# A change to a kernel

A Trainium2 kernel in Tile. Each change is traced through the code before it is run; then its result is given, and at the end why.

## The inputs

The reference program's inputs, by name, type and shape:

~~~text
L0_attn_x: float32 [8, 512, 128]
L0_attn_Wq: float32 [128, 128]
L0_attn_Wk: float32 [128, 128]
L0_attn_Wv: float32 [128, 1024]
L0_attn_Wo: float32 [1024, 128]
L0_ffn_w_gate: float32 [128, 8]
L0_ffn_c_fc: float32 [8, 128, 384]
L0_ffn_c_proj: float32 [8, 192, 128]
L1_attn_Wq: float32 [128, 128]
L1_attn_Wk: float32 [128, 128]
L1_attn_Wv: float32 [128, 128]
L1_attn_Wb: float32 [4, 128]
L1_attn_Wdec: float32 [4, 128]
L1_attn_Wmix: float32 [4, 128]
L1_attn_mix_bias: float32 [4]
L1_attn_wq_conv: float32 [128, 4]
L1_attn_wk_conv: float32 [128, 4]
L1_attn_wv_conv: float32 [128, 4]
L1_attn_onorm_w: float32 [32]
L1_attn_Wo: float32 [128, 128]
L1_ffn_wqkv: float32 [2, 128, 1536]
L1_ffn_q_scale: float32 [2, 64]
L1_ffn_k_scale: float32 [2, 64]
L1_ffn_wo: float32 [2, 512, 128]
L1_ffn_ln_g: float32 [2, 128]
L1_ffn_ln_b: float32 [2, 128]
L1_ffn_w1: float32 [2, 128, 682]
L1_ffn_b1: float32 [2, 682]
L1_ffn_w2: float32 [2, 341, 128]
L1_ffn_b2: float32 [2, 128]
~~~

## The kernel

This version passes the check below. Parts that the changes do not touch are left out, as marked.

~~~python
from contextlib import ExitStack
import numpy as np
import concourse.bass as bass
import concourse.tile as tile
# ... lines 5 to 10 stand in the diff
AX = mybir.AxisListType
PSUM = bass.MemoryType.PSUM
DRAM = bass.MemoryType.DRAM
P = 128
B, T, D = 8, 512, 128
N = B * T
NT = N // P
TPB = T // P
NEG = -1.0e30
def bc(ap, axis, n):
    u = ap.unsqueeze(axis)
    shape = list(u.shape)
    shape[axis] = n
    return u.to_broadcast(shape)
def strided(ap, dims):
    return bass.AP(tensor=ap.tensor, offset=ap.offset, ap=[list(ap.ap[0])] + [list(d) for d in dims])
class Consts:
    def __init__(self, nc, pool):
        self.ident = pool.tile([P, P], F32, name="ident")
        make_identity(nc, self.ident)
        self.ones = pool.tile([P, P], F32, name="ones")
        nc.vector.memset(self.ones, 1.0)
def rsqrt(nc, pool, v, tag):
    r = pool.tile(list(v.shape), F32, name=f"rsq_{tag}", tag=f"rsq{len(v.shape)}")
    h = pool.tile(list(v.shape), F32, name=f"rsh_{tag}", tag=f"rsh{len(v.shape)}")
    nc.scalar.activation(r, v, AF.Sqrt)
    nc.vector.reciprocal(r, r)
    nc.vector.tensor_tensor(h, r, r, ALU.mult)
    nc.vector.tensor_tensor(h, h, v, ALU.mult)
    nc.vector.tensor_scalar(h, h, -0.5, 1.5, ALU.mult, ALU.add)
    nc.vector.tensor_tensor(v, r, h, ALU.mult)
def layernorm_tokens(nc, pool, src, dst, tiles, tag):
    n = len(tiles)
    t0 = tiles[0]
    st = pool.tile([P, n, nc.vector.BN_STATS_DIM], F32, name=f"lnst_{tag}", tag="lnst")
    mv = pool.tile([P, n, 2], F32, name=f"lnmv_{tag}", tag="lnmv")
    for k, t in enumerate(tiles):
        nc.vector.bn_stats(st[:, k, :], src[:, t, :])
        nc.vector.bn_aggr(mv[:, k, :], st[:, k, :])
    rs = pool.tile([P, n], F32, name=f"lnrs_{tag}", tag="lnrs")
    nc.vector.tensor_scalar(rs, mv[:, :, 1], 1e-5, None, ALU.add)
    rsqrt(nc, pool, rs, tag)
    for k, t in enumerate(tiles):
        nc.vector.tensor_scalar(dst[:, t, :], src[:, t, :], mv[:, k, 0:1], rs[:, k : k + 1], ALU.subtract, ALU.mult)
def moe_route(nc, pool, psum, cst, xn, xnT, w_gate, tab):
# ... lines 56 to 63 left out
    mx = pool.tile([P, NT], F32, name="r_mx")
# ... lines 65 to 68 left out
    sm = pool.tile([P, NT], F32, name="r_sm")
# ... lines 70 to 92 left out
    before = pool.tile([P, P], F32, name="before")
# ... lines 94 to 102 left out
    cnt = pool.tile([P, NT, E], F32, name="r_cnt")
    nc.vector.tensor_copy(cnt, cnt_ps)
    inc = pool.tile([P, NT, E], F32, name="r_inc")
    for e in range(E):
        nc.vector.tensor_tensor_scan(inc[:, :, e], cst.ones[:, 0:NT], cnt[:, :, e], 0.0, ALU.mult, ALU.add)
    pos = pool.tile([P, NT, E], F32, name="r_pos")
    nc.vector.tensor_tensor(pos, inc, cnt, ALU.subtract)
    nc.vector.tensor_tensor(pos, pos, pre_ps, ALU.add)
    valid = pool.tile([P, NT, E], F32, name="r_valid")
    nc.vector.tensor_scalar(valid, pos, float(CAP), None, ALU.is_lt)
# ... lines 113 to 117 left out
    nc.vector.tensor_tensor(pos, pos, bc(base, 1, NT), ALU.add)
    wts, gidx = [], []
    for k in range(2):
        nc.vector.tensor_scalar(msk, rank, float(k), None, ALU.is_equal)
        wk = pool.tile([P, NT], F32, name=f"r_w{k}")
        sl = pool.tile([P, NT], F32, name=f"r_slot{k}")
        vl = pool.tile([P, NT], F32, name=f"r_vl{k}")
        for src, dst in ((p, wk), (pos, sl), (valid, vl)):
            nc.vector.tensor_tensor(tmp, msk, src, ALU.mult)
            nc.vector.tensor_reduce(dst, tmp, AX.X, ALU.add)
        off = pool.tile([P, NT], F32, name=f"r_off{k}")
        nc.vector.tensor_scalar(off, vl, -65536.0, 65536.0, ALU.mult, ALU.add)
        nc.vector.tensor_tensor(off, off, sl, ALU.add)
        si = pool.tile([P, NT], I32, name=f"r_si{k}")
        nc.vector.tensor_copy(si, off)
        nc.vector.tensor_tensor(sl, sl, vl, ALU.mult)
        gi = pool.tile([P, NT], I32, name=f"r_gi{k}")
        nc.vector.tensor_copy(gi, sl)
        wts.append(wk)
        gidx.append(gi)
        for t in range(NT):
            nc.gpsimd.indirect_dma_start(
                out=tab[:],
                out_offset=bass.IndirectOffsetOnAxis(ap=si[:, t : t + 1], axis=0),
                in_=xn[:, t, :],
                in_offset=None,
                bounds_check=E * CAP - 1,
# ... lines 145 to 152 stand in the diff
        tp = psum.tile([P, 4, P], F32, name=f"xe_ps{e}", tag="w")
        for t in range(4):
            nc.tensor.transpose(tp[:, t, :], xe[:, t, :], cst.ident)
        xeT = pool.tile([P, 512], F32, name=f"xeT{e}", tag="xeT")
        nc.scalar.copy(xeT, tp.rearrange("p t d -> p (t d)"))
# ... lines 158 to 176 stand in the diff
def moe_combine(nc, pool, tab2, wts, gidx, gate, groups):
    for q in groups:
        for t in range(4 * q, 4 * q + 4):
            gs = []
            for k in range(2):
                g = pool.tile([P, P], F32, name=f"g{k}_{t}", tag=f"g{k}")
                nc.gpsimd.indirect_dma_start(
                    out=g,
                    out_offset=None,
                    in_=tab2[:],
                    in_offset=bass.IndirectOffsetOnAxis(ap=gidx[k][:, t : t + 1], axis=0),
                )
                gs.append(g)
            nc.vector.tensor_scalar(gate[:, t, :], gs[0], wts[0][:, t : t + 1], None, ALU.mult)
            nc.vector.scalar_tensor_tensor(
                gate[:, t, :], gs[1], wts[1][:, t : t + 1], gate[:, t, :], ALU.mult, ALU.add
            )
# ... lines 194 to 218 stand in the diff
            out=self.mask[:, 384:512],
            in_=self.mask[:, 384:512],
            compare_op=ALU.is_ge,
            fill=NEG,
            base=0,
# ... lines 224 to 301 stand in the diff
                    self.mask[:, 512 - w : 512],
                    1.0,
# ... lines 304 to 347 stand in the diff
            cT = self.cx.tile([P, 8, P], F32, name=f"cT{b}_{t}", tag="cT", bufs=2)
            for hf in range(2):
                ps = psum.tile([P, 4, P], F32, name=f"cT_ps{b}_{t}_{hf}", tag="w")
                for c4 in range(4):
                    cc = 4 * hf + c4
                    nc.tensor.transpose(ps[:, c4, :], ctx[:, t, cc * P : (cc + 1) * P], cst.ident)
                nc.scalar.copy(cT[:, 4 * hf : 4 * hf + 4, :], ps)
            for cc in range(8):
# ... lines 356 to 385 stand in the diff
        wp = ctx.enter_context(tc.tile_pool(name="l0w", bufs=1))
# ... lines 387 to 396 stand in the diff
        tab2 = dram.tile([4096, D], F32, name="tab2")
        for k in range(8):
# ... lines 399 to 431 stand in the diff
        self.w = wp.tile([P, 4, 392], F32, name="d_w")
        small = wp.tile([8, P], F32, name="d_small")
        nc.sync.dma_start(out=small[0:4, :], in_=a["L1_attn_Wb"])
        nc.sync.dma_start(out=small[4:8, :], in_=a["L1_attn_Wmix"])
        ps = psum.tile([P, 4, P], F32, name="dw_ps", tag="w")
        nc.tensor.transpose(ps[:, 0, 0:8], small, cst.ident[0:8, 0:8])
        nc.vector.tensor_copy(self.w[:, 3, 384:392], ps[:, 0, 0:8])
        wdec = wp.tile([4, P], F32, name="d_wdec")
        nc.sync.dma_start(out=wdec, in_=a["L1_attn_Wdec"])
        ps = psum.tile([P, 4, P], F32, name="dd_ps", tag="w")
        nc.tensor.transpose(ps[:, 0, 0:4], wdec, cst.ident[0:4, 0:4])
        self.wdec = wp.tile([P, 4, 32], F32, name="d_wdecT")
        nc.vector.tensor_copy(self.wdec, bc(ps[:, 0, 0:4], 2, 32))
        self.mixb = wp.tile([1, 4], F32, name="d_mixb")
        nc.sync.dma_start(out=self.mixb, in_=a["L1_attn_mix_bias"])
        for k, nm in enumerate("qkv"):
            nat = wp.tile([P, P], F32, name=f"d_nat{nm}", tag="d_nat", bufs=2)
            nc.sync.dma_start(out=nat, in_=a[f"L1_attn_W{nm}"])
            cw = wp.tile([P, 4], F32, name=f"d_cw{nm}", tag="d_cw", bufs=2)
            nc.sync.dma_start(out=cw, in_=a[f"L1_attn_w{nm}_conv"])
            ps = psum.tile([P, 4, P], F32, name=f"dw_ps{nm}", tag="w")
            for j in range(4):
                sc = wp.tile([P, P], F32, name=f"d_sc{nm}{j}", tag="d_sc", bufs=2)
                nc.vector.tensor_scalar(sc, nat, cw[:, j : j + 1], None, ALU.mult)
                nc.tensor.transpose(ps[:, j, :], sc, cst.ident)
            nc.vector.tensor_copy(self.w[:, :, k * P : (k + 1) * P], ps)
        nat = wp.tile([P, P], F32, name="d_nato", tag="d_nat", bufs=2)
        nc.sync.dma_start(out=nat, in_=a["L1_attn_Wo"])
        on = wp.tile([P, 1], F32, name="d_on")
        for h in range(4):
            nc.sync.dma_start(out=on[32 * h : 32 * h + 32, :], in_=a["L1_attn_onorm_w"])
        ps = psum.tile([P, 4, P], F32, name="dwo_ps", tag="w")
        nc.tensor.transpose(ps[:, 0, :], nat, cst.ident)
        self.wo = wp.tile([P, P], F32, name="d_wo")
        nc.vector.tensor_scalar(self.wo, ps[:, 0, :], on, None, ALU.mult)
        self.strict = wp.tile([P, 32], F32, name="d_strict")
        self.incl = wp.tile([P, 32], F32, name="d_incl")
        self.block = wp.tile([P, P], F32, name="d_block")
        nc.gpsimd.memset(self.strict, -1.0)
        nc.gpsimd.memset(self.incl, 1.0)
        nc.gpsimd.memset(self.block, 0.0)
        for c in range(4):
            q = slice(32 * c, 32 * c + 32)
# ... lines 475 to 485 left out
    def group(self, tc, xp, g, s1T):
        nc, cst = self.nc, self.cst
        with ExitStack() as ctx:
            gp = ctx.enter_context(tc.tile_pool(name=f"dg{g}", bufs=1))
# ... lines 490 to 494 left out
    def _prepare(self, tc, ctx, xp, g):
        nc, cst, gp = self.nc, self.cst, self.gp
        sp = ctx.enter_context(tc.tile_pool(name=f"ds{g}", bufs=2))
        psum = ctx.enter_context(tc.tile_pool(name=f"dp{g}", bufs=3, space=PSUM))
# ... lines 499 to 502 left out
        vb = gp.tile([P, 4, 4, P], F32, name=f"d_vb{g}")
# ... lines 504 to 508 left out
        for bl in range(4):
# ... lines 510 to 533 left out
            gps = psum.tile([P, T], F32, name=f"d_gps{b}", tag="w")
            nc.tensor.matmul(
                gps, lhsT=self.wdec.rearrange("p h r -> p (h r)"), rhs=xp[:, b, 3 : 3 + T], start=True, stop=True
# ... lines 537 to 558 left out
        for bl in range(4):
            b = 4 * g + bl
            four = slice(4 * bl, 4 * bl + 4)
            qk = qkv[:, four, 0:256].rearrange("p t (h d) -> p t h d", d=32)
# ... lines 563 to 576 left out
        for dst, lt, rt, mask in ((A, kbT, kT, self.strict), (A2T, kT, qT, self.incl)):
            banks = [psa.tile([P, 16, 32], F32, name=f"d_aps{g}_{h}", tag="a") for h in range(4)]
            for bl in range(4):
                for t in range(4):
                    for c in range(4):
                        cols = slice(t * P + 32 * c, t * P + 32 * c + 32)
                        for h in range(4):
                            rows = slice(32 * h, 32 * h + 32)
# ... lines 585 to 608 left out
        TT = gp.tile([P, 64, 32], F32, name=f"d_TT{g}", tag="TT")
# ... lines 610 to 613 left out
    def _scan(self, tc, ctx, g, s1T):
        nc, cst, gp = self.nc, self.cst, self.gp
        qkv, bm, ema, vb, qT, kbT, TT, A2T = self.t
# ... lines 617 to 620 left out
        sp = ctx.enter_context(tc.tile_pool(name=f"dz{g}", bufs=2))
# ... lines 622 to 635 left out
        ms = sp.tile([P, 4, 16], F32, name=f"d_ms{g}", bufs=1)
        for t in range(4):
            O = ps2.tile([P, 4, P], F32, name=f"d_O{g}_{t}", tag="O")
            for c in range(4):
                r = slice(32 * c, 32 * c + 32)
                cols = slice(t * P + 32 * c, t * P + 32 * c + 32)
# ... lines 642 to 654 left out
                nc.scalar.copy(U[r], U_ps[r])
# ... lines 656 to 664 left out
                for b in range(4):
                    nc.tensor.matmul(O[r, b, :], lhsT=qT[:, b, cols], rhs=S[:, b, :], start=True, stop=False)
                    for h in range(4):
                        hd = slice(32 * h, 32 * h + 32)
# ... lines 669 to 672 left out
                nc.vector.tensor_tensor(S, S_ps, bc(self.block, 1, 4), ALU.mult)
            dl = sp.tile([P, 4, P], F32, name=f"d_dl{g}_{t}", tag="dl")
            nc.vector.tensor_tensor(dl, ema[:, :, t, :], O, ALU.subtract)
            d4 = dl.rearrange("p b (h d) -> p b h d", d=32)
            nc.vector.tensor_tensor(d4, d4, bc(mix[:, :, t, 4:8], 3, 32), ALU.mult)
            nc.vector.tensor_tensor(o_all[:, t], O, dl, ALU.add)
            sq = sp.tile([P, 4, P], F32, name=f"d_osq{g}_{t}", tag="osq")
            nc.scalar.activation(sq, o_all[:, t], AF.Square)
            nc.vector.tensor_reduce(
                ms[:, t, :], sq.rearrange("p b (h d) -> p (b h) d", d=32), AX.X, ALU.add
            )
        nc.vector.tensor_scalar(ms, ms, 1.0 / 32, 1e-5, ALU.mult, ALU.add)
        rsqrt(nc, sp, ms, f"dm{g}")
        o4 = o_all.rearrange("p t b (h d) -> p t (b h) d", d=32)
        nc.vector.tensor_tensor(o4, o4, bc(ms, 3, 32), ALU.mult)
        for b in range(4):
            ps = ps2.tile([P, T], F32, name=f"d_oT{g}_{b}", tag="R")
            for t in range(4):
                nc.tensor.transpose(ps[:, t * P : (t + 1) * P], o_all[:, t, b, :], cst.ident)
            oT = sp.tile([P, T], F32, name=f"d_oTs{g}_{b}", tag="oT")
            nc.scalar.copy(oT, ps)
# ... lines 694 to 712 stand in the diff
        with tc.tile_pool(name="dwps", bufs=4, space=PSUM) as psum:
            dl = Delta(nc, wp, psum, cst, a)
        for g in range(2):
            dl.group(tc, xp, g, s1T)
HID = 341
HCH = ((0, P), (P, P), (2 * P, HID - 2 * P))
def rotary_tables():
    half = np.arange(0, 64, 2, dtype=np.float32)
# ... lines 721 to 724 left out
    scale = ((half.astype(np.float64) + 25.6) / 89.6)[None, :] ** ((t - T // 2) / 32.0)[:, None].astype(np.float64)
    scale = np.concatenate([scale, scale], axis=-1)
# ... lines 727 to 729 left out
    return np.stack([cos * scale, sin * scale, cos / scale, sin / scale]).astype(np.float32)
class Ffn:
    def __init__(self, nc, ctx, tc, cst, a):
        self.nc, self.cst, self.a = nc, cst, a
        self.cp = ctx.enter_context(tc.tile_pool(name="fc", bufs=1))
        self.wp = ctx.enter_context(tc.tile_pool(name="fw", bufs=1))
        self.bp = ctx.enter_context(tc.tile_pool(name="fb", bufs=2))
        self.sp = ctx.enter_context(tc.tile_pool(name="fs", bufs=2))
        self.tp = ctx.enter_context(tc.tile_pool(name="ft", bufs=4))
        self.psum = ctx.enter_context(tc.tile_pool(name="fps", bufs=2, space=PSUM))
        self.pss = ctx.enter_context(tc.tile_pool(name="fpss", bufs=3, space=PSUM))
        self.psp = ctx.enter_context(tc.tile_pool(name="fpsp", bufs=2, space=PSUM))
        self.pso = ctx.enter_context(tc.tile_pool(name="fpso", bufs=1, space=PSUM))
        self.rot = self.cp.tile([P, 4, 4, 64], F32, name="f_rot")
        nc.sync.dma_start(out=self.rot, in_=a["rotary"].rearrange("k (t p) d -> p k t d", p=P))
        self.band = self.cp.tile([P, 192], F32, name="f_band")
        nc.gpsimd.memset(self.band, 0.0)
        nc.gpsimd.affine_select(
            out=self.band, in_=self.band, compare_op=ALU.is_ge, fill=NEG, base=0, pattern=[[1, 192]],
            channel_multiplier=-1,
        )
        nc.gpsimd.affine_select(
            out=self.band, in_=self.band, compare_op=ALU.is_ge, fill=NEG, base=64, pattern=[[-1, 192]],
            channel_multiplier=1,
        )
        self.mean = self.cp.tile([P, P], F32, name="f_mean")
        nc.vector.memset(self.mean, 1.0 / D)
    def weights(self, l):
        nc, a, wp, cst = self.nc, self.a, self.wp, self.cst
# ... lines 759 to 766 left out
        for k, (c0, n) in enumerate(HCH):
# ... lines 768 to 773 left out
        cols = wp.tile([P, 3], F32, name=f"f_cols{l}", tag="cols")
        for k, nm in enumerate(("ln_g", "ln_b", "b2")):
            nc.scalar.dma_start(out=cols[:, k : k + 1], in_=a[f"L1_ffn_{nm}"][l])
        self.lg, lb, self.b2 = cols[:, 0:1], cols[:, 1:2], cols[:, 2:3]
        for hf in range(2):
# ... lines 779 to 784 left out
        qk = wp.tile([1, P], F32, name=f"f_qk{l}", tag="qk")
        nc.sync.dma_start(out=qk[:, 0:64], in_=a["L1_ffn_q_scale"][l])
        nc.sync.dma_start(out=qk[:, 64:128], in_=a["L1_ffn_k_scale"][l])
        ps = self.psum.tile([P, P], F32, name=f"f_qkps{l}", tag="w")
        nc.tensor.matmul(ps, lhsT=cst.ones[0:1, :], rhs=qk, start=True, stop=True)
        self.tab = wp.tile([P, 4, 4, 64], F32, name=f"f_tab{l}", tag="tab")
# ... lines 791 to 801 left out
    def add_residual(self, y, b, ps, bias=None):
        nc = self.nc
        for rows, c in ((slice(0, 64), 0), (slice(64, 128), 1)):
# ... lines 805 to 809 left out
    def attention(self, y, l):
        self.proj = {}
        self._project(y, l, 0)
        steps = [(b, t) for b in range(B) for t in range(4)]
        pend = self._scores(l, *steps[0])
        for k, (b, t) in enumerate(steps):
            if t == 1 and b + 1 < B:
                self._project(y, l, b + 1)
            cur = pend
# ... lines 819 to 821 left out
    def _project(self, y, l, b):
        nc, cst = self.nc, self.cst
# ... lines 824 to 828 left out
        for t in range(4):
            h = y[:, b, t * P : (t + 1) * P]
            for m, dst in enumerate((q, k)):
# ... lines 832 to 837 left out
                rc = self.sp.tile([P, 8, 64], F32, name=f"f_rc{u}_{t}_{m}", tag="rc")
# ... lines 839 to 867 left out
    def _scores(self, l, b, t):
        nc = self.nc
        u = f"{l}_{b}"
        _, rq, qT, kT = self.proj[b]
        c0 = 64 if t == 0 else 0
        keys = slice(t * P - 64 + c0, (t + 1) * P)
        mx = self.tp.tile([P, 8], F32, name=f"f_mx{u}_{t}", tag="mx")
        sm = self.tp.tile([P, 8], F32, name=f"f_sm{u}_{t}", tag="sm")
        pr = self.sp.tile([P, 8, 192], F32, name=f"f_pr{u}_{t}", tag="pr")
        for pp in range(2):
            for s in range(2):
                sps = self.pss.tile([P, 2, 192], F32, name=f"f_s{u}_{t}_{pp}_{s}", tag="s")
                rows = slice(64 * s, 64 * s + 64)
# ... lines 881 to 889 left out
                for k2 in range(2):
                    hd = 2 * (2 * pp + k2) + s
                    nc.vector.tensor_tensor_reduce(
# ... lines 893 to 899 left out
                        accum_out=mx[:, hd : hd + 1],
# ... lines 901 to 903 left out
        for hd in range(8):
            nc.scalar.activation(
# ... lines 906 to 908 left out
                scale=rq[:, t, hd : hd + 1],
                bias=nb[:, hd : hd + 1],
                accum_out=sm[:, hd : hd + 1],
            )
        return pr, sm
    def _values(self, y, l, b, t, scored):
        nc, cst = self.nc, self.cst
        u = f"{l}_{b}"
        v = self.proj[b][0]
        pr, sm = scored
# ... lines 919 to 922 left out
        ops = self.pso.tile([P, 8, 64], F32, name=f"f_o{u}_{t}", tag="o")
        for hf in range(2):
# ... lines 925 to 927 left out
            pt = self.sp.tile([P, 4, P], F32, name=f"f_pt{u}_{t}_{hf}", tag="pt")
# ... lines 929 to 935 left out
            for i in range(4):
                hd = 4 * hf + i
                cols = slice(64 * hd, 64 * hd + 64)
# ... lines 939 to 945 left out
        ps = self.psum.tile([P, 4, P], F32, name=f"f_otp{u}_{t}", tag="w")
        of = o.rearrange("p h d -> p (h d)")
# ... lines 948 to 955 left out
    def feed_forward(self, y, l):
        nc, cst = self.nc, self.cst
# ... lines 958 to 960 left out
        for b in range(B):
            h = y[:, b, 0:T]
            mps = self.psum.tile([P, T], F32, name=f"f_mps{l}_{b}", tag="w")
# ... lines 964 to 973 left out
        nc.vector.tensor_scalar(rs, vps, 1e-5, None, ALU.add)
        rsqrt(nc, self.tp, rs, f"fv{l}")
        for b in range(B):
            rps = self.psum.tile([P, T], F32, name=f"f_rps{l}_{b}", tag="w")
            for t in range(4):
                k = 4 * b + t
                nc.tensor.matmul(
                    rps[:, t * P : (t + 1) * P],
                    lhsT=rs[:, k : k + 1].to_broadcast([P, P]),
                    rhs=cst.ident,
# ... lines 984 to 988 left out
            ms = []
            for k, (c0, n) in enumerate(HCH):
                gps = self.pss.tile([P, T], F32, name=f"f_g{l}_{b}_{k}", tag="s")
                nc.tensor.matmul(gps[0:n], lhsT=self.w1[:, HID + c0 : HID + c0 + n], rhs=hn, start=True, stop=True)
                gl = self.sp.tile([P, T], F32, name=f"f_gl{l}_{b}_{k}", tag="pp")
                nc.scalar.activation(gl[0:n], gps[0:n], AF.Gelu, bias=self.b1[0:n, 3 + k : 4 + k])
                aps = self.psp.tile([P, T], F32, name=f"f_a{l}_{b}_{k}", tag="p")
                nc.tensor.matmul(aps[0:n], lhsT=self.w1[:, c0 : c0 + n], rhs=hn, start=True, stop=True)
                m = self.sp.tile([P, T], F32, name=f"f_m{l}_{b}_{k}", tag=("rc", "rs", "pt")[k])
                nc.vector.scalar_tensor_tensor(
                    m[0:n], aps[0:n], self.b1[0:n, k : k + 1], gl[0:n], ALU.add, ALU.mult
                )
                ms.append(m)
            ps = self.psum.tile([P, T], F32, name=f"f_w2ps{l}_{b}", tag="w")
            for k, (c0, n) in enumerate(HCH):
                nc.tensor.matmul(ps, lhsT=self.w2[0:n, k, :], rhs=ms[k][0:n], start=(k == 0), stop=(k == 2))
            self.add_residual(y, b, ps, self.b2)
def skew(nc, xp, y):
    nc.gpsimd.memset(y[64:128, :, 0:1], 0.0)
    nc.gpsimd.memset(y[0:64, :, T : T + 1], 0.0)
    for b in range(B):
        nc.vector.tensor_copy(y[0:64, b, 0:T], xp[0:64, b, 3 : 3 + T])
        nc.scalar.copy(y[64:128, b, 1 : T + 1], xp[64:128, b, 3 : 3 + T])
def layer1_ffn(nc, tc, cst, a, y):
    with ExitStack() as ctx:
        f = Ffn(nc, ctx, tc, cst, a)
        for l in range(2):
# ... lines 1016 to 1022 stand in the diff
        for b in range(B):
            g = pool.tile([P, T + 1], F32, name=f"fin_g{b}", tag="g")
            nc.scalar.activation(g, y[:, b, :], AF.Silu)
            for rows, c in ((slice(0, 64), 0), (slice(64, 128), 1)):
                nc.vector.tensor_tensor(s1T[rows, b, :], s1T[rows, b, :], g[rows, c : c + T], ALU.mult)
            ps = psum.tile([P, 4, P], F32, name=f"fin_ps{b}", tag="w")
# ... lines 1029 to 1060 stand in the diff
    "L0_attn_Wk",
    "L0_attn_Wv",
    "L0_attn_Wo",
    "L0_ffn_w_gate",
    "L0_ffn_c_fc",
    "L0_ffn_c_proj",
    "L1_attn_Wq",
    "L1_attn_Wk",
    "L1_attn_Wv",
# ... lines 1070 to 1089 left out
_COLUMNS = {
# ... lines 1091 to 1094 left out
    "L1_ffn_ln_g": (2, D, 1),
    "L1_ffn_ln_b": (2, D, 1),
    "L1_ffn_b1": (2, 2 * HID, 1),
    "L1_ffn_b2": (2, D, 1),
}
def kernel(**inputs):
# ... lines 1101 to 1108 left out
    arrays, aps = {}, {}
    for name, v in data.items():
        arrays[f"in_{name}_dram"] = v
        aps[name] = nc.dram_tensor(f"in_{name}_dram", v.shape, mybir.dt.from_np(v.dtype), kind="ExternalInput").ap()
# ... lines 1113 to 1117 left out
~~~

## The check

Each version is built for the chip and then run in the instruction-level simulator with its race detector on. The run must end, and the outputs must be finite and agree with the reference within bounds. A version can fail by a data race, a semaphore race, a deadlock, NaN or inf, wrong values, a read of memory that it has not written, or a refusal by the build. The simulator fills memory that was never written with NaN and refuses most reads of bytes that still belong to an earlier tile. Tile gives a tile its slot at its first write; tiles of one tag take their slots in the order in which the code first writes them, while other ready work may be reordered; a deadlock over slots is found when the kernel is built.

## Change 1, to the kernel above

~~~diff
--- before.py
+++ after.py
@@ -5,6 +5,8 @@
 from concourse import mybir
 from concourse.masks import make_identity
 F32 = mybir.dt.float32
+F32R = mybir.dt.float32r
+BF16 = mybir.dt.bfloat16
 I32 = mybir.dt.int32
 AF = mybir.ActivationFunctionType
 ALU = mybir.AluOpType
@@ -145,8 +147,14 @@
                 oob_is_err=False,
             )
     return wts, gidx
-def moe_experts(nc, pool, psum, cst, tab, tab2, cfc, cp0, cp1, experts):
+def moe_experts(nc, pool, psum, cst, tab, tab2, c_fc, c_proj, experts):
     for e in experts:
+        cfc = pool.tile([P, 384], F32, name=f"cfc{e}", tag="cfc", bufs=2)
+        nc.sync.dma_start(out=cfc, in_=c_fc[e])
+        cp0 = pool.tile([P, P], F32, name=f"cp0_{e}", tag="cp0", bufs=2)
+        nc.sync.dma_start(out=cp0, in_=c_proj[e, 0:P, :])
+        cp1 = pool.tile([64, P], F32, name=f"cp1_{e}", tag="cp1", bufs=2)
+        nc.sync.dma_start(out=cp1, in_=c_proj[e, P:192, :])
         rows = slice(e * 512, (e + 1) * 512)
         xe = pool.tile([P, 4, P], F32, name=f"xe{e}", tag="xe")
         nc.sync.dma_start(out=xe, in_=tab[rows, :].rearrange("(t p) d -> p t d", p=P))
@@ -158,19 +166,19 @@
         ms = []
         for c0, n in ((0, P), (P, 64)):
             aps = psum.tile([P, 512], F32, name=f"ea{e}_{c0}", tag="w")
-            nc.tensor.matmul(aps[:n], lhsT=cfc[:, e, c0 : c0 + n], rhs=xeT, start=True, stop=True)
+            nc.tensor.matmul(aps[:n], lhsT=cfc[:, c0 : c0 + n], rhs=xeT, start=True, stop=True)
             sa = pool.tile([P, 512], F32, name=f"esa{e}_{c0}", tag="esa")
             nc.scalar.activation(sa[:n], aps[:n], AF.Silu)
             gps = psum.tile([P, 512], F32, name=f"eg{e}_{c0}", tag="w")
-            nc.tensor.matmul(gps[:n], lhsT=cfc[:, e, 192 + c0 : 192 + c0 + n], rhs=xeT, start=True, stop=True)
+            nc.tensor.matmul(gps[:n], lhsT=cfc[:, 192 + c0 : 192 + c0 + n], rhs=xeT, start=True, stop=True)
             m = pool.tile([P, 512], F32, name=f"em{e}_{c0}", tag=f"em{c0}")
             nc.vector.tensor_tensor(m[:n], gps[:n], sa[:n], ALU.mult)
             ms.append(m)
         ops = psum.tile([P, 4, P], F32, name=f"eo{e}", tag="w")
         for t in range(4):
             cols = slice(t * P, (t + 1) * P)
-            nc.tensor.matmul(ops[:, t, :], lhsT=ms[0][:, cols], rhs=cp0[:, e, :], start=True, stop=False)
-            nc.tensor.matmul(ops[:, t, :], lhsT=ms[1][:64, cols], rhs=cp1[:, e, :], start=False, stop=True)
+            nc.tensor.matmul(ops[:, t, :], lhsT=ms[0][:, cols], rhs=cp0, start=True, stop=False)
+            nc.tensor.matmul(ops[:, t, :], lhsT=ms[1][:64, cols], rhs=cp1, start=False, stop=True)
         oe = pool.tile([P, 4, P], F32, name=f"oe{e}", tag="oe")
         nc.vector.tensor_copy(oe, ops)
         nc.scalar.dma_start(out=tab2[rows, :].rearrange("(t p) d -> p t d", p=P), in_=oe)
@@ -194,25 +202,15 @@
         g4 = gate[:, 4 * q : 4 * q + 4, :]
         nc.scalar.activation(g4, g4, AF.Silu)
 class Attn0:
-    def __init__(self, nc, ctx, tc, cst, wpool, Wq, Wk, Wv, Wo):
+    def __init__(self, nc, ctx, tc, cst, wpool, dram, Wq, Wk, Wv, Wo):
         self.nc, self.cst = nc, cst
-        self.wq = wpool.tile([P, 4, 4, 32], F32, name="wq0")
-        self.wk = wpool.tile([P, 4, 4, 32], F32, name="wk0")
+        self.wqk = wpool.tile([P, 2, P], F32, name="wqk0")
+        nc.sync.dma_start(out=self.wqk[:, 0, :], in_=Wq)
+        nc.sync.dma_start(out=self.wqk[:, 1, :], in_=Wk)
         self.wv = wpool.tile([P, 1024], F32, name="wv0")
         self.wo = wpool.tile([P, 8, P], F32, name="wo0")
-        for w, src, nm in ((self.wq, Wq, "q"), (self.wk, Wk, "k")):
-            raw = wpool.tile([P, P], F32, name=f"wraw_{nm}", tag="wraw")
-            nc.sync.dma_start(out=raw, in_=src)
-            nc.vector.memset(w, 0.0)
-            nc.vector.tensor_copy(
-                w.rearrange("p g i k -> p (g i) k")[:, :, 0:8], raw.rearrange("p (h k) -> p h k", k=8)
-            )
         nc.scalar.dma_start(out=self.wv, in_=Wv)
         nc.scalar.dma_start(out=self.wo, in_=Wo.rearrange("(c p) d -> p c d", p=P))
-        krow = wpool.tile([P, 4, 32], F32, name="krowT")
-        nc.vector.memset(krow, 0.0)
-        nc.vector.memset(krow[:, :, 8:9], 1.0)
-        self.krowT = krow
         self.mask = wpool.tile([P, 512], F32, name="mask0")
         nc.gpsimd.memset(self.mask, 0.0)
         nc.gpsimd.affine_select(
@@ -224,78 +222,79 @@
             pattern=[[-1, P]],
             channel_multiplier=1,
         )
-        self.maskT = wpool.tile([P, P], F32, name="maskT0")
-        nc.gpsimd.memset(self.maskT, 0.0)
+        maskT = wpool.tile([P, P], F32, name="maskT0")
+        nc.gpsimd.memset(maskT, 0.0)
         nc.gpsimd.affine_select(
-            out=self.maskT,
-            in_=self.maskT,
+            out=maskT,
+            in_=maskT,
             compare_op=ALU.is_ge,
             fill=NEG,
             base=0,
             pattern=[[1, P]],
             channel_multiplier=-1,
         )
-        self.maxes = []
-        for k in range(2):
-            m = wpool.tile([P, 4, P], F32, name=f"maxes{k}")
-            nc.gpsimd.memset(m, 0.0)
-            self.maxes.append(m)
-        self.vp = ctx.enter_context(tc.tile_pool(name="a0v", bufs=1))
-        self.qk = ctx.enter_context(tc.tile_pool(name="a0qk", bufs=2))
+        self.maskT = wpool.tile([P, P], BF16, name="maskT0b")
+        nc.vector.tensor_copy(self.maskT, maskT)
+        self.identb = wpool.tile([P, P], BF16, name="ident0b")
+        nc.vector.tensor_copy(self.identb, cst.ident)
+        self.QS, self.KS, self.qk_d, self.m_d = [], [], [], []
+        for n in range(2):
+            self.QS.append(wpool.tile([P, 4, T], F32R, name=f"QS{n}"))
+            self.KS.append(wpool.tile([P, 4, T], F32R, name=f"KS{n}"))
+            nc.gpsimd.memset(self.KS[n].bitcast(F32), 1.0)
+            self.qk_d.append(dram.tile([4, P, T], F32, name=f"qk_d{n}"))
+            self.m_d.append(dram.tile([2, 16, T], F32, name=f"m_d{n}"))
+        self.vp = ctx.enter_context(tc.tile_pool(name="a0v", bufs=2))
+        self.qk = ctx.enter_context(tc.tile_pool(name="a0qk", bufs=1))
         self.pt = ctx.enter_context(tc.tile_pool(name="a0pt", bufs=2))
         self.cx = ctx.enter_context(tc.tile_pool(name="a0cx", bufs=1))
         self.sm = ctx.enter_context(tc.tile_pool(name="a0sm", bufs=4))
-        self.pss = ctx.enter_context(tc.tile_pool(name="a0pss", bufs=4, space=PSUM))
-        self.psc = ctx.enter_context(tc.tile_pool(name="a0psc", bufs=2, space=PSUM))
-    def start(self, psum):
+        self.pss = ctx.enter_context(tc.tile_pool(name="a0pss", bufs=5, space=PSUM))
+        self.psc = ctx.enter_context(tc.tile_pool(name="a0psc", bufs=1, space=PSUM))
+    def values(self, psum, xnT, b, hf):
         nc = self.nc
-        kps = psum.tile([P, P], F32, name="krow_ps", tag="w")
-        nc.tensor.transpose(kps, self.krowT.rearrange("p i k -> p (i k)"), self.cst.ident)
-        self.krow = self.sm.tile([P, 1], F32, name="krow", bufs=1)
-        nc.vector.tensor_copy(self.krow, kps[:, 0:1])
-    def values(self, psum, xnT, b):
-        nc = self.nc
-        vb = self.vp.tile([P, 4, 16, 65], F32, name=f"vb{b}", tag="vb")
+        vb = self.vp.tile([P, 4, 8, 65], F32, name=f"vb{b}_{hf}", tag="vb")
         nc.gpsimd.memset(vb[:, :, :, 64:65], 1.0)
         for t in range(4):
-            for hf in range(2):
-                ps = psum.tile([P, 512], F32, name=f"v_ps{b}_{t}_{hf}", tag="w")
-                nc.tensor.matmul(
-                    ps,
-                    lhsT=xnT[:, b * T + t * P : b * T + (t + 1) * P],
-                    rhs=self.wv[:, hf * 512 : (hf + 1) * 512],
-                    start=True,
-                    stop=True,
-                )
-                nc.scalar.copy(
-                    vb[:, t, 8 * hf : 8 * hf + 8, 0:64], ps.rearrange("p (h d) -> p h d", d=64)
-                )
+            ps = psum.tile([P, 512], F32, name=f"v_ps{b}_{t}_{hf}", tag="w")
+            nc.tensor.matmul(
+                ps,
+                lhsT=xnT[:, b * T + t * P : b * T + (t + 1) * P],
+                rhs=self.wv[:, hf * 512 : (hf + 1) * 512],
+                start=True,
+                stop=True,
+            )
+            nc.scalar.copy(vb[:, t, :, 0:64], ps.rearrange("p (h d) -> p h d", d=64))
         return vb
-    def queries(self, psum, xnT, b, g):
-        nc, cst = self.nc, self.cst
-        tok = slice(b * T, (b + 1) * T)
-        qps = psum.tile([P, 512], F32, name=f"q_ps{b}_{g}", tag="w")
-        nc.tensor.matmul(
-            qps, lhsT=self.wq[:, g].rearrange("p i k -> p (i k)"), rhs=xnT[:, tok], start=True, stop=True
-        )
-        q1 = self.qk.tile([P, 512], F32, name=f"q1_{b}_{g}", tag="q1")
-        nc.scalar.copy(q1, qps)
-        kps = psum.tile([P, 512], F32, name=f"k_ps{b}_{g}", tag="w")
-        nc.tensor.matmul(
-            kps, lhsT=self.wk[:, g].rearrange("p i k -> p (i k)"), rhs=xnT[:, tok], start=True, stop=True
-        )
-        k1 = self.qk.tile([P, 512], F32, name=f"k1_{b}_{g}", tag="k1")
-        nc.scalar.activation(k1, kps, AF.Identity, bias=self.krow)
-        mxs = self.maxes[g % 2]
+    def stack(self, psum, xnT, b):
+        nc = self.nc
+        n = b % 2
+        hl = self.qk.tile([P, 4, T], F32R, name=f"hl{b}", tag="hl")
+        for m in range(2):
+            ps = psum.tile([P, T], F32, name=f"qk_ps{b}_{m}", tag="w")
+            nc.tensor.matmul(ps, lhsT=self.wqk[:, m, :], rhs=xnT[:, b * T : (b + 1) * T], start=True, stop=True)
+            nc.scalar.copy(hl[:, 2 * m, :], ps)
+            nc.vector.tensor_tensor(hl[:, 2 * m + 1, :], ps, hl[:, 2 * m, :], ALU.subtract)
+        nc.sync.dma_start(out=self.qk_d[n].rearrange("s p t -> p s t"), in_=hl.bitcast(F32))
+        for dst, parts in ((self.QS[n], (0, 0, 1)), (self.KS[n], (2, 3, 2))):
+            for r, s in enumerate(parts):
+                src = self.qk_d[n][s].rearrange("(g i d) t -> i d g t", i=4, d=8)
+                for i in range(4):
+                    r0 = 32 * i + 8 * r
+                    nc.sync.dma_start(out=dst[r0 : r0 + 8].bitcast(F32), in_=src[i])
+    def maxima(self, b, g, mxs):
+        nc = self.nc
+        q, k = self.QS[b % 2], self.KS[b % 2]
         for qb in range(4):
             w = (qb + 1) * P
             for i in range(4):
-                rows = slice(32 * i, 32 * i + 32)
+                rows = slice(32 * i, 32 * i + 24)
                 s = self.pss.tile([P, 512], F32, name=f"s{b}_{g}_{qb}_{i}", tag="s")
                 nc.tensor.matmul(
-                    s[:, 0:w], lhsT=q1[rows, qb * P : (qb + 1) * P], rhs=k1[rows, 0:w], start=True, stop=True
+                    s[:, 0:w], lhsT=q[rows, g, qb * P : (qb + 1) * P], rhs=k[rows, g, 0:w], start=True, stop=True
                 )
                 jk = self.sm.tile([P, 512], F32, name=f"jk{b}_{g}_{qb}_{i}", tag="jk", bufs=2)
+                h = 4 * g + i
                 nc.vector.tensor_tensor_reduce(
                     jk[:, 0:w],
                     s[:, 0:w],
@@ -304,44 +303,68 @@
                     -3.0e38,
                     ALU.add,
                     ALU.max,
-                    accum_out=mxs[:, qb, 32 * i + 8 : 32 * i + 9],
+                    accum_out=mxs[:, qb, h : h + 1],
                 )
-        mps = psum.tile([P, 512], F32, name=f"m_ps{b}_{g}", tag="w")
+    def place_maxima(self, psum, b, mxs):
+        nc, cst = self.nc, self.cst
+        n = b % 2
+        ps = psum.tile([16, T], F32, name=f"m_ps{b}", tag="w")
         for qb in range(4):
-            nc.tensor.transpose(mps[:, qb * P : (qb + 1) * P], mxs[:, qb, :], cst.ident)
-        q2 = self.qk.tile([P, 512], F32, name=f"q2_{b}_{g}", tag="q2")
-        nc.vector.tensor_tensor(q2, q1, mps, ALU.subtract)
-        return k1, q2
-    def probs(self, b, h, k1, q2):
+            nc.tensor.transpose(ps[:, qb * P : (qb + 1) * P], mxs[:, qb, :], cst.ident)
+        mh = self.qk.tile([16, 2, T], F32R, name=f"mh{b}", tag="mh")
+        nc.scalar.activation(mh[:, 0, :], ps, AF.Copy, scale=-1.0)
+        nc.vector.scalar_tensor_tensor(mh[:, 1, :], ps, -1.0, mh[:, 0, :], ALU.mult, ALU.subtract)
+        nc.sync.dma_start(out=self.m_d[n].rearrange("s h t -> h s t"), in_=mh.bitcast(F32))
+        src = self.m_d[n].rearrange("s (g i) t -> i s g t", i=4)
+        for i in range(4):
+            r0 = 32 * i + 24
+            nc.sync.dma_start(out=self.QS[n][r0 : r0 + 2].bitcast(F32), in_=src[i])
+    PTC = (0, 512, 1024, 896)
+    def probs(self, b, hp):
         nc = self.nc
-        i = h % 4
-        rows = slice(32 * i, 32 * i + 32)
-        pt = self.pt.tile([P, 4, 512], F32, name=f"pt{b}_{h}", tag="pt")
-        for j in range(4):
+        q, k = self.QS[b % 2], self.KS[b % 2]
+        pt = self.pt.tile([P, 2, 1280], F32, name=f"pt{b}_{hp}", tag="pt")
+        sc = float(8.0**-0.5)
+        def block(s, c0, e, j):
+            h = 2 * hp + e
+            g, i = h // 4, h % 4
+            rows = slice(32 * i, 32 * i + 26)
             w = 512 - j * P
-            s = self.pss.tile([P, 512], F32, name=f"st{b}_{h}_{j}", tag="s")
             nc.tensor.matmul(
-                s[:, 0:w], lhsT=k1[rows, j * P : (j + 1) * P], rhs=q2[rows, j * P : 512], start=True, stop=True
-            )
-            nc.vector.tensor_tensor(s[:, 0:P], s[:, 0:P], self.maskT, ALU.add)
-            nc.scalar.activation(pt[:, j, j * P : 512], s[:, 0:w], AF.Exp, scale=float(8.0**-0.5))
+                s[:, c0 : c0 + w], lhsT=k[rows, g, j * P : (j + 1) * P], rhs=q[rows, g, j * P : T],
+                start=True, stop=False,
+            )
+            nc.tensor.matmul(s[:, c0 : c0 + P], lhsT=self.identb, rhs=self.maskT, start=False, stop=True)
+        for e in range(2):
+            for n, js in enumerate(((0,), (1, 3))):
+                s = self.pss.tile([P, 512], F32, name=f"st{b}_{hp}_{e}_{n}", tag="s")
+                for j in js:
+                    block(s, self.PTC[j] - 512 * n, e, j)
+                nc.scalar.activation(pt[:, e, 512 * n : 512 * n + 512], s, AF.Exp, scale=sc)
+        s = self.pss.tile([P, 2, 256], F32, name=f"st{b}_{hp}_2", tag="s")
+        for e in range(2):
+            block(s.rearrange("p e q -> p (e q)"), 256 * e, e, 2)
+        nc.scalar.activation(pt[:, :, 1024:1280], s, AF.Exp, scale=sc)
         return pt
-    def weigh(self, b, h, pt, vb, ctx):
+    def weigh(self, b, hp, pt, vb, ctx):
         nc = self.nc
-        c = self.psc.tile([P, 4, 65], F32, name=f"c{b}_{h}", tag="c")
-        for qb in range(4):
-            for j in range(qb + 1):
-                nc.tensor.matmul(
-                    c[:, qb, :],
-                    lhsT=pt[:, j, qb * P : (qb + 1) * P],
-                    rhs=vb[:, j, h, :],
-                    start=(j == 0),
-                    stop=(j == qb),
-                )
-        rc = self.sm.tile([P, 4], F32, name=f"rc{b}_{h}", tag="rc")
-        nc.vector.reciprocal(rc, c[:, :, 64])
-        nc.vector.tensor_tensor(ctx[:, :, h * 64 : (h + 1) * 64], c[:, :, 0:64], bc(rc, 2, 64), ALU.mult)
-    def project(self, psum, b, ctx, s_all):
+        for e in range(2):
+            h = 2 * hp + e
+            c = self.psc.tile([P, 4, 65], F32, name=f"c{b}_{h}", tag="c")
+            for qb in range(4):
+                for j in range(qb + 1):
+                    c0 = self.PTC[j] + (qb - j) * P
+                    nc.tensor.matmul(
+                        c[:, qb, :],
+                        lhsT=pt[:, e, c0 : c0 + P],
+                        rhs=vb[:, j, h % 8, :],
+                        start=(j == 0),
+                        stop=(j == qb),
+                    )
+            rc = self.sm.tile([P, 4], F32, name=f"rc{b}_{h}", tag="rc")
+            nc.vector.reciprocal(rc, c[:, :, 64])
+            nc.vector.tensor_tensor(ctx[:, :, h * 64 : (h + 1) * 64], c[:, :, 0:64], bc(rc, 2, 64), ALU.mult)
+    def project(self, psum, b, ctx):
         nc, cst = self.nc, self.cst
         sps = self.psc.tile([P, 4, P], F32, name=f"so_ps{b}", tag="c")
         for t in range(4):
@@ -356,30 +379,44 @@
                 nc.tensor.matmul(
                     sps[:, t, :], lhsT=cT[:, cc, :], rhs=self.wo[:, cc, :], start=(cc == 0), stop=(cc == 7)
                 )
-        nc.vector.tensor_copy(s_all[:, 4 * b : 4 * b + 4, :], sps)
-    def run(self, psum, xnT, s_all, between):
-        groups = [(b, g) for b in range(B) for g in range(4)]
-        kq = self.queries(psum, xnT, 0, 0)
-        pt = self.probs(0, 0, *kq)
-        for n, (b, g) in enumerate(groups):
-            if g == 0:
-                vb = self.values(psum, xnT, b)
+        s = self.cx.tile([P, 4, P], F32, name=f"s0_{b}", tag="s0", bufs=3)
+        nc.vector.tensor_copy(s, sps)
+        return s
+    def run(self, psum, xnT, after):
+        def mx(b):
+            return self.sm.tile([P, 4, 16], F32, name=f"mxs{b}", tag="mxs", bufs=2)
+        self.stack(psum, xnT, 0)
+        mxs = mx(0)
+        for g in range(4):
+            self.maxima(0, g, mxs)
+        self.place_maxima(psum, 0, mxs)
+        vb = [self.values(psum, xnT, 0, 0), None]
+        steps = [(b, hp) for b in range(B) for hp in range(8)]
+        pt = self.probs(0, 0)
+        for n, (b, hp) in enumerate(steps):
+            if hp == 0:
                 ctx = self.cx.tile([P, 4, 1024], F32, name=f"ctx{b}", tag="ctx")
-            nxt = groups[n + 1] if n + 1 < len(groups) else None
-            for i in range(4):
-                cur = pt
-                if i == 1 and nxt:
-                    kq2 = self.queries(psum, xnT, *nxt)
-                if i < 3:
-                    pt = self.probs(b, 4 * g + i + 1, *kq)
-                elif nxt:
-                    kq = kq2
-                    pt = self.probs(nxt[0], 4 * nxt[1], *kq)
-                self.weigh(b, 4 * g + i, cur, vb, ctx)
-            if g == 3:
-                self.project(psum, b, ctx, s_all)
-                between(b)
-def layer0(nc, tc, cst, a, x, dram):
+                if b + 1 < B:
+                    self.stack(psum, xnT, b + 1)
+                    mxs = mx(b + 1)
+            cur = pt
+            if n + 1 < len(steps):
+                pt = self.probs(*steps[n + 1])
+            if b + 1 < B:
+                if hp in (1, 2, 4, 5):
+                    self.maxima(b + 1, (1, 2, 4, 5).index(hp), mxs)
+                if hp == 6:
+                    self.place_maxima(psum, b + 1, mxs)
+            if hp == 2:
+                vb[1] = self.values(psum, xnT, b, 1)
+            if hp == 6 and b + 1 < B:
+                nxt = self.values(psum, xnT, b + 1, 0)
+            self.weigh(b, hp, cur, vb[hp // 4], ctx)
+            if hp == 7:
+                s = self.project(psum, b, ctx)
+                vb = [nxt, None]
+                after(b, s)
+def layer0(nc, tc, cst, a, xin, x1, dram):
     with ExitStack() as ctx:
         big = ctx.enter_context(tc.tile_pool(name="l0big", bufs=1))
         psum = ctx.enter_context(tc.tile_pool(name="l0ps", bufs=2, space=PSUM))
@@ -387,10 +424,9 @@
         rp = ctx.enter_context(tc.tile_pool(name="l0r", bufs=1))
         lp = ctx.enter_context(tc.tile_pool(name="l0ln", bufs=2))
         ep = ctx.enter_context(tc.tile_pool(name="l0e", bufs=1))
-        gp = ctx.enter_context(tc.tile_pool(name="l0g", bufs=4))
+        gp = ctx.enter_context(tc.tile_pool(name="l0g", bufs=2))
         xn = big.tile([P, NT, D], F32, name="xn0")
         xnT = big.tile([P, N], F32, name="xnT0")
-        s_all = big.tile([P, NT, D], F32, name="s0")
         zero = wp.tile([P, 512], F32, name="zero")
         nc.gpsimd.memset(zero, 0.0)
         tab = dram.tile([4096, D], F32, name="tab")
@@ -399,33 +435,36 @@
             nc.gpsimd.dma_start(
                 out=tab[k * 512 : (k + 1) * 512, :].rearrange("(p t) d -> p (t d)", p=P), in_=zero
             )
-        at = Attn0(nc, ctx, tc, cst, wp, a["L0_attn_Wq"], a["L0_attn_Wk"], a["L0_attn_Wv"], a["L0_attn_Wo"])
-        cfc = wp.tile([P, 8, 384], F32, name="cfc")
-        nc.scalar.dma_start(out=cfc, in_=a["L0_ffn_c_fc"].rearrange("e d f -> d e f"))
-        cp0 = wp.tile([P, 8, P], F32, name="cp0")
-        nc.scalar.dma_start(out=cp0, in_=a["L0_ffn_c_proj"][:, 0:P, :].rearrange("e f d -> f e d"))
-        cp1 = wp.tile([64, 8, P], F32, name="cp1")
-        nc.scalar.dma_start(out=cp1, in_=a["L0_ffn_c_proj"][:, P:192, :].rearrange("e f d -> f e d"))
-        at.start(psum)
-        for q in range(4):
-            layernorm_tokens(nc, lp, x, xn, list(range(8 * q, 8 * q + 8)), f"a{q}")
         for q in range(8):
+            xt = lp.tile([P, 4, D], F32, name=f"x0_{q}", tag="x0")
+            nc.sync.dma_start(out=xt, in_=xin[q * T : (q + 1) * T, :].rearrange("(t p) d -> p t d", p=P))
+            layernorm_tokens(nc, lp, xt, xn[:, 4 * q : 4 * q + 4, :], list(range(4)), f"a{q}")
             ps = psum.tile([P, 4, P], F32, name=f"xnT_ps{q}", tag="w")
             for k in range(4):
                 nc.tensor.transpose(ps[:, k, :], xn[:, 4 * q + k, :], cst.ident)
             nc.scalar.copy(xnT[:, q * 512 : (q + 1) * 512], ps.rearrange("p k d -> p (k d)"))
+        at = Attn0(
+            nc, ctx, tc, cst, wp, dram, a["L0_attn_Wq"], a["L0_attn_Wk"], a["L0_attn_Wv"], a["L0_attn_Wo"]
+        )
         wts, gidx = moe_route(nc, rp, psum, cst, xn, xnT, a["L0_ffn_w_gate"], tab)
         gate = xn
-        def between(b):
-            if b == 3:
-                moe_experts(nc, ep, psum, cst, tab, tab2, cfc, cp0, cp1, range(8))
-            if b == 5:
+        held = []
+        def after(b, s):
+            held.append((b, s))
+            if b == 0:
+                moe_experts(nc, ep, psum, cst, tab, tab2, a["L0_ffn_c_fc"], a["L0_ffn_c_proj"], range(8))
+                return
+            if b == 1:
                 moe_combine(nc, gp, tab2, wts, gidx, gate, range(8))
-        at.run(psum, xnT, s_all, between)
-        for b in range(B):
-            ts = slice(4 * b, 4 * b + 4)
-            nc.vector.tensor_tensor(s_all[:, ts, :], s_all[:, ts, :], gate[:, ts, :], ALU.mult)
-            nc.vector.tensor_tensor(x[:, ts, :], x[:, ts, :], s_all[:, ts, :], ALU.add)
+            for b, s in held:
+                xr = gp.tile([P, 4, D], F32, name=f"xr{b}", tag="xr")
+                rows = slice(b * T, (b + 1) * T)
+                nc.sync.dma_start(out=xr, in_=xin[rows, :].rearrange("(t p) d -> p t d", p=P))
+                nc.gpsimd.tensor_tensor(s, s, gate[:, 4 * b : 4 * b + 4, :], ALU.mult)
+                nc.gpsimd.tensor_tensor(xr, xr, s, ALU.add)
+                nc.sync.dma_start(out=x1[rows, :].rearrange("(t p) d -> p t d", p=P), in_=xr)
+            held.clear()
+        at.run(psum, xnT, after)
 class Delta:
     def __init__(self, nc, wp, psum, cst, a):
         self.nc, self.cst = nc, cst
@@ -694,19 +733,20 @@
             wps = ps2.tile([P, T], F32, name=f"d_wo{g}_{b}", tag="O")
             nc.tensor.matmul(wps, lhsT=self.wo, rhs=oT, start=True, stop=True)
             nc.vector.tensor_copy(s1T[:, 4 * g + b, :], wps)
-def transpose_normalized(nc, tc, cst, x, xp):
+def transpose_normalized(nc, tc, cst, x1, xp):
     with ExitStack() as ctx:
         lp = ctx.enter_context(tc.tile_pool(name="t1", bufs=2))
         psum = ctx.enter_context(tc.tile_pool(name="t1ps", bufs=4, space=PSUM))
         nc.gpsimd.memset(xp[:, :, 0:3], 0.0)
-        for q in range(4):
-            xn = lp.tile([P, 8, D], F32, name=f"xn1_{q}", tag="xn")
-            layernorm_tokens(nc, lp, x[:, 8 * q : 8 * q + 8, :], xn, list(range(8)), f"b{q}")
-            for k in range(2):
-                ps = psum.tile([P, 4, P], F32, name=f"xp_ps{q}_{k}", tag="w")
-                for t in range(4):
-                    nc.tensor.transpose(ps[:, t, :], xn[:, 4 * k + t, :], cst.ident)
-                nc.scalar.copy(xp[:, 2 * q + k, 3 : 3 + T], ps.rearrange("p t d -> p (t d)"))
+        for b in range(B):
+            x = lp.tile([P, 4, D], F32, name=f"x1_{b}", tag="x1")
+            nc.sync.dma_start(out=x, in_=x1[b * T : (b + 1) * T, :].rearrange("(t p) d -> p t d", p=P))
+            xn = lp.tile([P, 4, D], F32, name=f"xn1_{b}", tag="xn")
+            layernorm_tokens(nc, lp, x, xn, list(range(4)), f"b{b}")
+            ps = psum.tile([P, 4, P], F32, name=f"xp_ps{b}", tag="w")
+            for t in range(4):
+                nc.tensor.transpose(ps[:, t, :], xn[:, t, :], cst.ident)
+            nc.scalar.copy(xp[:, b, 3 : 3 + T], ps.rearrange("p t d -> p (t d)"))
 def layer1_attention(nc, tc, cst, a, xp, s1T):
     with ExitStack() as ctx:
         wp = ctx.enter_context(tc.tile_pool(name="dw", bufs=1))
@@ -1016,7 +1056,7 @@
             f.weights(l)
             f.attention(y, l)
             f.feed_forward(y, l)
-def finish(nc, tc, cst, x, y, s1T, out):
+def finish(nc, tc, cst, x1, y, s1T, out):
     with ExitStack() as ctx:
         pool = ctx.enter_context(tc.tile_pool(name="fin", bufs=3))
         psum = ctx.enter_context(tc.tile_pool(name="finps", bufs=4, space=PSUM))
@@ -1029,32 +1069,28 @@
             for t in range(4):
                 nc.tensor.transpose(ps[:, t, :], s1T[:, b, t * P : (t + 1) * P], cst.ident)
             o = pool.tile([P, 4, P], F32, name=f"fin_o{b}", tag="o")
-            nc.vector.tensor_tensor(o, x[:, 4 * b : 4 * b + 4, :], ps, ALU.add)
+            nc.sync.dma_start(out=o, in_=x1[b * T : (b + 1) * T, :].rearrange("(t p) d -> p t d", p=P))
+            nc.vector.tensor_tensor(o, o, ps, ALU.add)
             nc.sync.dma_start(out=out[b * T : (b + 1) * T, :].rearrange("(t p) d -> p t d", p=P), in_=o)
 def network(tc, out, a):
     nc = tc.nc
     with ExitStack() as ctx:
         cp = ctx.enter_context(tc.tile_pool(name="const", bufs=1))
         dram = ctx.enter_context(tc.tile_pool(name="dram", bufs=1, space=DRAM))
-        x = cp.tile([P, NT, D], F32, name="x")
         xin = a["L0_attn_x"].rearrange("b t d -> (b t) d")
-        for q in range(4):
-            rows = slice(q * 8 * P, (q + 1) * 8 * P)
-            nc.sync.dma_start(
-                out=x[:, 8 * q : 8 * q + 8, :], in_=xin[rows, :].rearrange("(t p) d -> p t d", p=P)
-            )
+        x1 = dram.tile([N, D], F32, name="x1")
         cst = Consts(nc, cp)
-        layer0(nc, tc, cst, a, x, dram)
+        layer0(nc, tc, cst, a, xin, x1, dram)
         yp = ctx.enter_context(tc.tile_pool(name="resid", bufs=1))
         y = yp.tile([P, B, T + 1], F32, name="y")
         s1T = yp.tile([P, B, T], F32, name="s1T")
         with tc.tile_pool(name="xp", bufs=1) as xpp:
             xp = xpp.tile([P, B, T + 3], F32, name="xp")
-            transpose_normalized(nc, tc, cst, x, xp)
+            transpose_normalized(nc, tc, cst, x1, xp)
             skew(nc, xp, y)
             layer1_attention(nc, tc, cst, a, xp, s1T)
         layer1_ffn(nc, tc, cst, a, y)
-        finish(nc, tc, cst, x, y, s1T, out.rearrange("b t d -> (b t) d"))
+        finish(nc, tc, cst, x1, y, s1T, out.rearrange("b t d -> (b t) d"))
 _INS = [
     "L0_attn_x",
     "L0_attn_Wq",
~~~

### Trace

1. Hunks in order.
- `F32R` and `BF16` names are added.
- `moe_experts`: weights are loaded per expert, tags `cfc`, `cp0`, `cp1`, bufs 2.
- `Attn0.__init__`: new `wqk`, bf16 `maskT` and `identb`, two `QS`/`KS` F32R tiles, DRAM `qk_d`/`m_d`. PSUM pools become 5+1 and `a0v` gets 2 bufs.
- `values` handles half the heads; `stack`, `maxima`, `place_maxima`, `probs` and `weigh` are rewritten, the last two in head pairs.
- `project` returns `s` (tag `s0`, bufs 3). `run` pipelines across b.
- `layer0`, `transpose_normalized`, `finish`, `network`: the resident `x` becomes DRAM `x1`; `s_all` disappears.

2. Space. PSUM in layer 0: `l0ps` 2, `a0pss` 5, `a0psc` 1, which is exactly 8 banks. Tiles of 512 fp32 and `[16, T]` each fit 2 KiB.
SBUF changes per partition. Removed: x 16 KiB, s_all 16, expert weights 20, wq/wk/raw/krow about 5, maxes 4, q1/k1/q2 12, two `g` bufs per tag 2. Added: QS/KS 32, hl+mh 12, pt 4, s0 6, expert slots 5, xr 4, x0 4, wqk 1, small items about 1. That is about 75 removed against 69 added. `vb` is 8320 x 2 where it was 16640 x 1. The total falls.

3. Expert weights. `c_fc[e]` is [128,384] and `c_proj[e, P:192, :]` is [64,128], matching the tiles. Slices 0:128, 128:192, 192:320 and 320:384 stay inside `cfc`. At e=2 slot 0 waits for expert 0's matmuls, issued earlier, so no circle forms.

4. `stack` numbers. `wqk[:, m, :]` gives output partition h*8+d. `hl` planes are q_hi, q_lo, k_hi, k_lo, each written before the DMA to `qk_d`. `"(g i d) t -> i d g t"` then `src[i]` is [8,4,512], the shape of `dst[r0 : r0 + 8]`. Parts (0,0,1) against (2,3,2) give hi·hi + hi·lo + lo·hi. The dropped lo·lo term is small, so reduced precision per operand does not become a wrong score. Only one operand of the subtract is in PSUM, as the Trainium skill's PSUM page requires.

5. Does the DMA cast? The DMA page allows casts only from GpSimd, and a float32r destination always casts. Here both ends carry `.bitcast(F32)` and the DRAM tiles are F32, so the sync queue copies plainly. A builder rule on who must round float32r operands is not printed; hi and lo were written as F32R by ScalarE and VectorE, then moved unchanged, and 1.0 is exact.

6. Unwritten rows? QS rows 32i..32i+23 come from `stack`, rows 32i+24 and +25 from `place_maxima`. `maxima` reads 24 rows, `probs` 26. Rows 26..31 of QS are never read. KS rows 24 and 25 hold the memset 1.0, and the K DMAs touch only 24 rows per quadrant. For i=3 that is 96..121, inside 128.

7. `maxima`/`place_maxima`. `mxs` is [128,4,16]; four g, four qb and four i fill all 64 columns. The transpose of [128,16] with `ident` lands [16,128] in `ps`. `mh` = hi and lo of -m; `m_d` viewed `i s g t` gives [2,4,T], matching `QS[n][r0 : r0 + 2]`. Since s - max is scaled by the same positive factor inside Exp, exponents do not exceed about 0, so no inf arises there.

8. `probs` banks. Tile n=0 takes block j=0, columns 0..511. Tile n=1 takes j=1 at 512-512=0, width 384, then j=3 at 896-512=384, width 128. The third takes j=2 for e=0 at 0 and e=1 at 256. Could a later `start=True` spoil an earlier group in the bank? The clear takes bits, not data. Each block's mask matmul with `start=False` follows its own start at once, before the next start, so it adds to the set bits. Every column read by Exp has been written.

9. Is the mask product finite? `identb` holds 0 and 1; bf16 holds about -1e30; 0 times that is 0. Exp of the scaled value is 0. The test q - p >= 0 fits key-by-query orientation.

10. Row tiles in one bank: e=0 and e=1 use different i in the third tile, for hp=0 rows 0..25 and 32..57. The PSUM page says different row tiles may not write one bank at the same time. Between those two stands the full 128-row `identb` matmul of e=0, which occupies every row group, including both neighbours'. The 32-row tiles are thus not adjacent, and the tensor engine page has matmuls start and complete in program order. Whether the checker treats a 32-row and a 128-row write as different tiles is not said. This remains the delicate spot.

11. `weigh`: c0 = PTC[j] + (qb-j)*128. j=0: 0..511; j=1: 512..895; j=2: 1024..1279; j=3: 896..1023. All lie inside 1280 and match what Exp wrote. `h % 8` with `vb[hp // 4]` selects the right half.

12. `run` trips. b=0: `vb` (0,0) precedes the loop; hp=2 writes (0,1), before its first use at hp=4. hp=6 makes (1,0) in the slot of (0,0), last read at hp=3. hp=7 issues `probs(1,0)` after `place_maxima(1)` at hp=6, with maxima groups 0..3 at hp 1,2,4,5. A middle trip b=3 writes QS[0] at hp=0; the last reader, `probs(2,7)`, was issued at hp=6 of b=2. At b=7 no next stack occurs and `nxt` keeps an old, unused value.

13. Slot deadlock? `c` has one bank: each `weigh` reads it before the next, and `project` empties it into `s`. `s0` holds b=0 and b=1; `after(1)` consumes both, then each trip consumes one. The fourth `s` waits only on earlier GpSimd work.

14. `after`: b=0 runs the experts and returns with `held`=[0]; b=1 combines all 32 tiles, then stores 0 and 1; b=2..7 store one each. `gate` aliases `xn`; the scatters read xn earlier, and Tile tracks that overwrite. GpSimd operands are all SBUF. All 4096 rows of `x1` are written before `transpose_normalized` and `finish` read them, through the same Tile-tracked DRAM mechanism as `tab2`. `x0`, `x1_{b}` and `o` are loaded before use.

15. Weighing: shapes, slots, bits and lifetimes all close. The riskiest new access is the mask accumulation and paired heads in one bank; `start=False` on the full-row `identb` matmul, placed between the two row tiles, closes it. Residual risk lies in float32r builder rules and row-tile checks. The expectation is a pass.

Verdict before the run: it passes the check (chance of passing: 72 in 100).

### Result

The version failed with a data race.

~~~text
PsumBankConflict: PSUM bank conflict (core 0): PE WRITE(st0_0_2_1086) and the earlier PE WRITE(st0_0_2_1086) both use PSUM bank 4, partitions 0-31, and nothing orders them: the earlier instruction is PE instruction #170 and engine PE is only synchronized with PE instructions through #155. PSUM collision: two Tensor Engine matmuls from different row tiles (stationary operands at SBUF partitions 0 and 32, tiling mode 32x128) write the same PSUM bank quadrant (partitions 0-127 and 0-127) without ordering. The PE array runs different row tiles of one tiling mode concurrently; on trn2 this is NRT error 1004 (PSUM_COLLISION) at 4 or more fp32 columns per matmul and silently wrong sums at 1-2 columns.
Prior Instruction I-1087 :  PE Matmult out=[dt.float32@st0_0_2_1086_set:[[512, 128], [1, 256]]] in=[dt.float32r@QS0_380_set+256:[[2048, 26], [1, 256]], dt.float32r@KS0_381_set+256:[[2048, 26], [1, 128]]] start_tensor_calc=True stop_tensor_calc=False tile_size=(32, 128) tile_position=(0, 0) 
Current Instruction I-1089 :  PE Matmult out=[dt.float32@st0_0_2_1086_set+256:[[512, 128], [1, 256]]] in=[dt.float32r@QS0_380_set+65792:[[2048, 26], [1, 256]], dt.float32r@KS0_381_set+65792:[[2048, 26], [1, 128]]] start_tensor_calc=True stop_tensor_calc=False tile_size=(32, 128) tile_position=(32, 0) 
~~~

## Trying a fix

Step 10 names the place but wrongly lets it stand. In `probs`, the third tile, `st0_0_2_1086`, takes `block(..., 256 * e, e, 2)` for both heads. For hp=0, I-1087 (e=0) uses stationary partition 0 and columns 0..255; I-1089 (e=1) uses partition 32 and columns 256..511 of the same bank 4. The `identb` matmul between them supplies no wait: PE is synchronized only through #155, while the earlier write is #170. The change's shared `[P, 2, 256]` tile set this off. The j=2 block of each head needs its own PSUM tile, hence its own bank. Tiles n=0 and n=1 each keep one head, and `maxima` uses one tile per head, so neither repeats the slip. The PSUM budget is full, so `a0pss` must keep five one-bank slots.

~~~diff
--- before.py
+++ after.py
@@ -337,13 +337,10 @@
             nc.tensor.matmul(s[:, c0 : c0 + P], lhsT=self.identb, rhs=self.maskT, start=False, stop=True)
         for e in range(2):
-            for n, js in enumerate(((0,), (1, 3))):
+            for n, js in enumerate(((0,), (1, 3), (2,))):
+                w = min(512, 1280 - 512 * n)
                 s = self.pss.tile([P, 512], F32, name=f"st{b}_{hp}_{e}_{n}", tag="s")
                 for j in js:
                     block(s, self.PTC[j] - 512 * n, e, j)
-                nc.scalar.activation(pt[:, e, 512 * n : 512 * n + 512], s, AF.Exp, scale=sc)
-        s = self.pss.tile([P, 2, 256], F32, name=f"st{b}_{hp}_2", tag="s")
-        for e in range(2):
-            block(s.rearrange("p e q -> p (e q)"), 256 * e, e, 2)
-        nc.scalar.activation(pt[:, :, 1024:1280], s, AF.Exp, scale=sc)
+                nc.scalar.activation(pt[:, e, 512 * n : 512 * n + w], s[:, 0:w], AF.Exp, scale=sc)
         return pt
     def weigh(self, b, hp, pt, vb, ctx):
~~~

Each probability tile now holds one head, hence one 32-row tile. For n=2, j=2 starts at 1024 - 1024 = 0, and Exp reads exactly the 256 written columns into 1024..1279. Each `probs` call takes six tiles from the same five slots, each emptied by its own Exp, so no bank is added and no circle forms. The failed run stopped in the first pair, so later float32r values, DRAM ordering or slot faults may still show. Chance of passing: 77 in 100.

The patched version passed the check.

The run confirms that one head per score tile removes the conflict; it was not run on a chip. This cures the fault and keeps paired heads in `pt`, giving up only the joint `Exp` for j=2: six tiles and six `Exp` calls replace five. "needs its own PSUM tile" is too strong: pairing heads of equal `h % 4` would also serve. "must keep five" is wrong: five is the ceiling, and fewer would also fit.

## Why change 1 failed

The Trainium skill's PSUM page decides it: different row tiles of one tiling mode must not write one bank and quadrant at the same time, and software has to order them. Disjoint columns do not help. Before the change, `st{b}_{h}_{j}` gave each head and block its own tile.

That page gives error 1004 on the chip at 4 or more columns. Whether the full-row matmul between the two separates them on silicon was not run.

The trace in hindsight. Step 10 went wrong. It found the exact place and stated the rule, then closed it on "occupies every row group" and on matmuls that "start and complete in program order". Queue order is not the synchronisation that the rule asks for: the tensor engine page shows row tiles overlapping, with starts about 4 ns apart, although matmuls finish in order.

The printed code showed it: `h % 4` is 0 and 1 inside one `s` for an even `hp`, 2 and 3 for an odd one, and no wait on another engine stands between the two calls of `block`.

Step 15 repeated the error, naming `start=False` as part of what closes it; that flag governs accumulation, not concurrency. Step 8's account of the bits answers a different question. The layout of step 11 holds, and the patched version keeps it. Step 6 has a harmless slip: for i=3 the 24 rows that the K DMAs write are 96..119, and 96..121 are the 26 rows that `probs` reads.

To carry over. When a change packs several matmuls into one PSUM bank, compute the start partition of each one's operands; writes from different row tiles of one tiling mode into one bank and quadrant need a real ordering, and neither disjoint columns nor a full-row matmul between them was accepted as one here.
